# A change to a kernel

A Trainium2 kernel in raw Bass. Each change is traced through the code before it is run; then its result is given, and at the end why.

## The inputs

The reference program's inputs, by name, type and shape:

~~~text
L0_attn_x: float32 [4, 2048, 256]
L0_attn_Wq_down: float32 [256, 1024]
L0_attn_Wk_down: float32 [256, 1024]
L0_attn_Wv_down: float32 [256, 1024]
L0_attn_Wq_up_c: float32 [64, 8]
L0_attn_Wq_up_e: float32 [64, 8]
L0_attn_Wk_up_c: float32 [64, 8]
L0_attn_Wk_up_e: float32 [64, 8]
L0_attn_Wv_up: float32 [64, 16]
L0_attn_Wc: float32 [256, 256]
L0_ffn_Wr: float32 [256, 8]
L0_ffn_br: float32 [8]
L0_ffn_W1: float32 [8, 256, 512]
L0_ffn_b1: float32 [8, 512]
L0_ffn_W2: float32 [8, 512, 256]
L0_ffn_b2: float32 [8, 256]
~~~

## The kernel

This version passes the check below. Parts that the changes do not touch are left out, as marked.

~~~python
from contextlib import ExitStack
import math
import concourse.bass as bass
from concourse import mybir
P = 128
B, T, C = 4, 2048, 256
H, L, DH = 16, 64, 16
DHE = DH // 2
E, F = 8, 512
EPS = 1e-5
TB = 512
TILES = TB // P
CH = T // TB
NB = B * CH
QT = T // P
CC = C // P
HP = H // 2
GH = 4
HG = H // GH
NG = B * HG
VW = DH + 1
PARTS = 2
PRIMED = 1
ALU = mybir.AluOpType
ACT = mybir.ActivationFunctionType
AX = mybir.AxisListType
# ... lines 27 to 32 left out
    def __init__(self, engine, sem, base=0):
        self.engine, self.sem, self.base, self.n = engine, sem, base, 0
# ... lines 35 to 40 left out
        last = nc.vector.bn_stats(stats[:, j, :], x[:, j, :])
# ... lines 42 to 44 left out
        last = nc.vector.bn_aggr(mv[:, j, :], stats[:, j, :])
# ... lines 46 to 51 left out
    for _ in range(3):
# ... lines 53 to 66 left out
    nc.gpsimd.affine_select(out=ident[:, :], in_=ident[:, :], compare_op=ALU.not_equal, fill=1.0, base=0,
                            pattern=[[-1, P]], channel_multiplier=1).then_inc(sem, 1)
# ... lines 69 to 73 left out
    last = NB // 2 - 1
    body(NB - 2, 0, last, lambda: first(NB - 1, 1, last))
    body(NB - 1, 1, last, lambda: None)
def project(nc, x, downs, ups, rope_cos, rope_sin, parts_dram, v_dram):
    NDOWN = 3
    with ExitStack() as ctx:
        def sb(name, shape, dt):
            return ctx.enter_context(nc.sbuf_tensor(name, shape, dt))
        def sem(name):
            return ctx.enter_context(nc.semaphore(name))
        def bank(name):
            return ctx.enter_context(nc.psum_tensor(name, [P, 512], F32))
        ident = sb("ident1", [P, P], F32)
# ... lines 87 to 124 left out
        dve_alone = sem("dve_alone1")
        pool_alone = sem("pool_alone1")
# ... lines 127 to 212 left out
        def _(act):
# ... lines 214 to 223 left out
            def turn_rows(n, u, k):
                for a in range(CC):
                    act.wait_ge(xt_turned, CC * n + a + 1 + PRIMED)
                    nc.scalar.copy(xt_hi[:, u, a, :], ps_t[a][:, :]).then_inc(xt_hi_made, 1)
            def body(n, u, k, start_next):
                act.wait_ge(parts_out[u], k * (4 * 16) + 16 * PRIMED)
                act.wait_ge(v_stored[u], k * 16 + 16 * PRIMED)
                for i in range(2):
                    act.wait_ge(projected, 4 * n + i + 1)
                    nc.scalar.copy(parts[:, u, i, 0, :], ps_p[i][:, :]).then_inc(part1_made, 1)
                act.wait_ge(raw_read, 2 * n + PRIMED)
                for i in range(2):
                    act.wait_ge(projected, 4 * n + i + 3)
                    nc.scalar.copy(raw[:, i, :], ps_p[2 + i][:, :]).then_inc(raw_copied, 1)
                for j in range(2):
                    act.wait_ge(v_projected, 2 * n + j + 1)
                    for s in range(2):
                        last = nc.scalar.copy(
                            v_out[:, u, :, 2 * j + s, :, 0:DH],
                            ps_v[j][:, s * C:(s + 1) * C].rearrange("p (a h d) -> p a h d", a=HG, h=GH))
                    last.then_inc(v_copied, 1)
                start_next()
                for i in range(2):
                    act.wait_ge(turned_made, 2 * n + i + 1)
                    nc.scalar.copy(parts[:, u, 2 + i, 0, :], turned[:, i, :]).then_inc(part1_made, 1)
            pipeline(act, turn_rows, body)
        @block.vector
        def _(dve):
            for s in (raw_read, plain_made, xt_lo_made):
                dve.sem_inc(s, PRIMED)
            def fold_low():
                for m in range(NDOWN):
                    dve.wait_ge(w_hi_made, m + 1)
                    nc.vector.tensor_tensor(out=w_lo[:, m, :, :].rearrange("p a n -> p (a n)"), in0=ps_p[m][:, :],
                                            in1=w_hi[:, m, :, :].bitcast(F32).rearrange("p a n -> p (a n)"),
                                            op=ALU.subtract).then_inc(w_made, 1)
# ... lines 260 to 271 left out
            def body(n, u, k, start_next):
                for a in range(CC):
                    dve.wait_ge(xt_hi_made, CC * n + a + 1)
                    nc.vector.tensor_tensor(out=xt_lo[:, u, a, :], in0=ps_t[a][:, :],
                                            in1=xt_hi[:, u, a, :].bitcast(F32),
                                            op=ALU.subtract).then_inc(xt_lo_made, 1)
                start_next()
                dve.wait_ge(turned_split, 2 * n + PRIMED)
                dve.sem_inc(dve_alone, 1)
                for i in range(2):
                    dve.wait_ge(raw_copied, 2 * n + i + 1 + PRIMED)
                    dve.sem_inc(dve_alone, 1)
                    nc.vector.stream_shuffle(swapped[:, i, :], raw[:, i, :],
                                             [j ^ H for j in range(32)]).then_inc(swap_made, 1)
                    nc.vector.tensor_tensor(out=turned[:, i, :], in0=raw[:, i, :],
                                            in1=cos[:, bass.ds(n % CH * TB, TB)],
                                            op=ALU.mult).then_inc(raw_read, 1)
                for i in range(2):
                    dve.wait_ge(part1_made, 4 * n + i + 1)
                    nc.vector.tensor_tensor(out=parts[:, u, i, 1, :], in0=ps_p[i][:, :],
                                            in1=parts[:, u, i, 0, :].bitcast(F32),
                                            op=ALU.subtract).then_inc(plain_made, 1)
                for i in range(2):
                    dve.wait_ge(raw_read, 2 * n + i + 1 + PRIMED)
                    dve.wait_ge(sine_made, 2 * n + i + 1)
                    nc.vector.tensor_tensor(out=turned[:, i, :], in0=turned[:, i, :],
                                            in1=swapped[:, i, :], op=ALU.add).then_inc(turned_made, 1)
            pipeline(dve, normalise, body)
        @block.tensor
        def _(pe):
# ... lines 302 to 316 left out
            for m in range(NDOWN):
                for a in range(CC):
                    for pair in range(HP):
                        to = ps_p[m][:, a * C:(a + 1) * C]
                        if m < 2:
                            to = to.rearrange("p (f j h) -> p f j h", f=2, j=DHE)[:, :, :, 2 * pair:2 * pair + 2]
                        else:
                            to = to[:, pair * 2 * DH:(pair + 1) * 2 * DH]
                        last = nc.tensor.matmul(to, down_t[:, m, pair, a * P:(a + 1) * P],
# ... lines 326 to 328 left out
                                                skip_group_check=True)
                last.then_inc(folded, 1)
            pe.wait_ge(w_made, NDOWN)
            with pe.Fori(0, NB // 2) as k:
                for u in range(2):
# ... lines 334 to 336 left out
                    for a in range(CC):
                        for j in range(TILES):
                            last = nc.tensor.transpose(ps_t[a][:, j * P:(j + 1) * P],
                                                       xn[:, u, j, a * P:(a + 1) * P], ident[:, :])
                        last.then_inc(xt_turned, 1)
                    pe.wait_ge(xt_lo_made, CC * n + CC + PRIMED)
                    for i, (m, half) in enumerate(PROJ):
                        pe.wait_ge(plain_made if i < 2 else raw_copied, 2 * n + PRIMED)
                        for a in range(CC):
                            cols = slice(half * P, (half + 1) * P)
# ... lines 347 to 352 left out
                        for a in range(CC):
                            cols = slice(j * P, (j + 1) * P)
                            last = three_products(nc, ps_v[j // 2][:, (j % 2) * C:(j % 2 + 1) * C],
                                                  (xt_hi[:, u, a, cols], xt_lo[:, u, a, cols]),
                                                  (w_hi[:, 2, a, :], w_lo[:, 2, a, :]),
                                                  a == 0 and j % 2 == 0, a == CC - 1)
                        if j % 2:
                            last.then_inc(v_projected, 1)
STACK = 3 * DH
ROWS = STACK + PARTS
HALF_ROWS = 64
EARLY = 12
# ... lines 365 to 375 stand in the diff
    while at < len(pieces):
        n = 2 if len(groups) % 2 == 0 else 1
        groups.append(pieces[at:at + n])
        at += n
# ... lines 380 to 404 stand in the diff
        tile_free[tile], issued = start + max(width / clock, 110), start
# ... lines 406 to 427 stand in the diff
            return "columns" if kind == "sum" else "rows"
        def start_of(kind):
# ... lines 430 to 436 stand in the diff
        mode = m
        if kind == "max":
            e = maxes[at]
            at += 1
            plan.append(e)
# ... lines 442 to 453 stand in the diff
            plan.append(("scores", k))
            end = max(columns(h % 2, TB - STEP_LOW[step], ready[kind]) for step, h in groups[k])
            widths = [TB - STEP_LOW[step] for step, _ in groups[k]]
            for w in widths if len(set(widths)) > 1 else [sum(widths)]:
# ... lines 458 to 498 stand in the diff
        def sem(name):
            return ctx.enter_context(nc.semaphore(name))
        q_st = sb("q_st", [P, 2, 2, T], F32R)
        k_st = sb("k_st", [P, 2, 2, T], F32R)
        v_sb = sb("v_sb", [P, 2, QT, GH, VW], F32)
        prob = sb("prob", [P, PROBS * GH, TB], F32)
        out_sb = sb("out_sb", [P, CH, TB], F32)
        y_sb = sb("y_sb", [P, 2, TILES, GH, DH], F32)
        rec = sb("rec", [P, 2, TILES, GH], F32)
        ident = sb("ident2", [P, P], F32)
        causal = sb("causal", [P, TB], F32)
        junk = sb("junk", [P, SLOTS, 2, TB], F32)
        maxes = sb("maxes", [P, GH, QT, CH], F32)
        minus = sb("minus", [P, GH * EARLY], F32)
        minus_rows = sb("minus_rows", [GH * EARLY, PARTS, P], F32R)
        ps_s = [ctx.enter_context(nc.psum_tensor(f"ps_s{i}", [P, 2 - i, 512], F32)) for i in range(2)]
        ps_m = [ctx.enter_context(nc.psum_tensor(f"ps_m{i}", [P, 2, 512], F32)) for i in range(SLOTS)]
        ps_o = ctx.enter_context(nc.psum_tensor("ps_o", [P, 512], F32))
        ident_made = sem("ident_made2")
        causal_made = sem("causal_made")
        ones_made = sem("ones_made")
        maxes_clear = sem("maxes_clear")
        banks_clear = sem("banks_clear")
        loaded = sem("loaded")
        scores_made = sem("scores_made")
        exp_made = sem("exp_made")
        masked = sem("masked")
        summed = sem("summed")
# ... lines 527 to 535 stand in the diff
        high_made = sem("high_made")
        rows_out = sem("rows_out")
# ... lines 538 to 602 stand in the diff
            nc.gpsimd.memset(maxes[:, :, :, :], NEG).then_inc(maxes_clear, 1)
            nc.gpsimd.memset(causal[:, :], 0.0).then_inc(causal_made, 1)
            pool.wait_ge(causal_made, 1)
            nc.gpsimd.affine_select(out=causal[:, TB - P:TB], in_=causal[:, TB - P:TB], compare_op=ALU.is_ge,
                                    fill=NEG, base=0, pattern=[[-1, P]],
# ... lines 608 to 666 stand in the diff
                                                   ALU.max)
                w = piece_width(qt, kc)
                for i in range(2):
                    last = nc.vector.tensor_tensor_reduce(junk[:, slot, i, 0:w], bank[:, i, 0:w],
# ... lines 671 to 812 stand in the diff
SLOT_TILES = TOP * B * T // P + E
CLEAR = 8
def mix(nc, x, y_dram, wc, wr, br, w1, w2, w_sb, logits, xn_dram, x1_dram, xs_dram):
    w_hi, w_lo = w_sb
    with ExitStack() as ctx:
        def sb(name, shape, dt):
            return ctx.enter_context(nc.sbuf_tensor(name, shape, dt))
        def sem(name):
            return ctx.enter_context(nc.semaphore(name))
        def bank(name):
            return ctx.enter_context(nc.psum_tensor(name, [P, 512], F32))
        ident = sb("ident3", [P, P], F32)
# ... lines 825 to 830 left out
        yt = sb("yt", [P, 1, CC, TB], F32)
# ... lines 832 to 855 left out
        dve_alone = sem("dve_alone3")
        sp_alone = sem("sp_alone3")
        pool_alone = sem("pool_alone3")
        pe_alone = sem("pe_alone3")
# ... lines 860 to 894 left out
            def load(n, u):
                sp.dma_start(y_in[:, u, :, :], y_v[n, :, :, :]).then_inc(y_loaded[u], 16)
                sp.dma_start(x_in[:, u, :, :], x_v[n, :, :, :]).then_inc(y_loaded[u], 16)
# ... lines 898 to 940 left out
        def _(pool):
# ... lines 942 to 944 left out
            with pool.Fori(0, NB // 2) as k:
                def split(i):
                    chunk = W_PER_LOOP * k + (i % W_PER_LOOP) + (i // W_PER_LOOP) * (NB // 2 * W_PER_LOOP)
                    pool.wait_ge(raw_in, 16 * 2 * W_PER_LOOP * (k + 1))
                    pool.sem_inc(pool_alone, 1)
# ... lines 950 to 1049 left out
def dispatch(nc, logits, tile_numbers, slots, shares, expert_of, xn_dram, xs_dram):
    NT = NB * TILES
    with ExitStack() as ctx:
        def sb(name, shape, dt=F32):
            return ctx.enter_context(nc.sbuf_tensor(name, shape, dt))
        def sem(name):
            return ctx.enter_context(nc.semaphore(name))
# ... lines 1057 to 1069 left out
        tiles = sb("tiles", [P, E])
        ends = [sb(f"ends{i}", [P, E]) for i in range(2)]
        base = sb("base", [P, E])
        slot = sb("slot", [P, NT])
# ... lines 1074 to 1082 left out
        step = sem("gate_step")
# ... lines 1084 to 1090 left out
        pool_alone = sem("pool_alone4")
        sp_alone = sem("sp_alone4")
        dve_alone = sem("dve_alone4")
# ... lines 1094 to 1221 left out
        def sem(name):
            return ctx.enter_context(nc.semaphore(name))
# ... lines 1224 to 1227 left out
        ident = sb("ident5", [P, P])
        rows = sb("rows", [P, 2, C])
# ... lines 1230 to 1238 left out
        rows_in = [sem(f"rows_in{u}") for u in range(2)]
# ... lines 1240 to 1249 left out
        y_stored = [sem(f"ys_stored{u}") for u in range(2)]
        pe_alone = sem("pe_alone5")
        sp_alone = sem("sp_alone5")
        dve_alone = sem("dve_alone5")
# ... lines 1254 to 1270 left out
            def load(s, u):
                sp.dma_start(rows[:, u, :], xs_v[s, :, :]).then_inc(rows_in[u], 16)
# ... lines 1273 to 1421 left out
        def sem(name):
            return ctx.enter_context(nc.semaphore(name))
# ... lines 1424 to 1428 left out
        copied = sem("slots_copied6")
# ... lines 1430 to 1434 left out
        sp_alone, pool_alone, dve_alone = sem("sp_alone6"), sem("pool_alone6"), sem("dve_alone6")
# ... lines 1436 to 1441 left out
            def load(n, u):
                sp.dma_start(acc[:, u, :, :], x1_v[n, :, :, :]).then_inc(x1_in[u], 16)
# ... lines 1444 to 1482 left out
            def body(n, u, k, start_next):
                start_next()
                dve.wait_ge(x1_in[u], 16 * (k + 1))
                dve.sem_inc(dve_alone, 1)
                dve.wait_ge(shares_copied, n + 1)
                dve.sem_inc(dve_alone, 1)
                dve.wait_ge(gathered[u], GATHERS * (k + 1))
                dve.sem_inc(dve_alone, 1)
                for i in range(TOP):
                    for j in range(TILES):
                        last = nc.vector.scalar_tensor_tensor(
                            out=acc[:, u, j, :], in0=found[:, u, i, j, :], scalar=block_shares[:, u, i, j:j + 1],
                            in1=acc[:, u, j, :], op0=ALU.mult, op1=ALU.add)
                    if i == 0:
                        last.then_inc(half_made, 1)
                        dve.wait_ge(half_made, n + 1)
                        dve.sem_inc(dve_alone, 1)
                last.then_inc(acc_made, 1)
# ... lines 1501 to 1503 left out
    v_dram = nc.dram_tensor("v_dram", (HG, P, B * T // P, GH, VW), F32).ap()
    minus_dram = [nc.dram_tensor(f"minus_dram{late}", (PARTS, GH, n, P), F32).ap()
                  for late, n in enumerate((EARLY, QT - EARLY))]
    y_dram = nc.dram_tensor("y_dram", (B * T, C), F32).ap()
# ... lines 1508 to 1546 left out
~~~

## The check

Each version is built for the chip and then run in the instruction-level simulator with its race detector on. The run must end, and the outputs must be finite and agree with the reference within bounds. A version can fail by a data race, a semaphore race, a deadlock, NaN or inf, wrong values, a read of memory that it has not written, or a refusal by the build. The simulator fills memory that was never written with NaN and refuses most reads of bytes that still belong to an earlier tile.

## Change 1, to the kernel above

~~~diff
--- before.py
+++ after.py
@@ -365,11 +365,12 @@
 NEG = -3.0e38
 SLOTS = 2
 PROBS = 6
-AHEAD = 6
 DEEP = 4
+AHEAD = 2
 HOLD = {"max": -180, "scores": -300, "sum": 0, "turn_out": 0}
-STEP_LIST = [(c, kt) for c in range(CH) for kt in range((c + 1) * TILES)]
-STEP_LOW = [max(0, kt - c * TILES) * P for c, kt in STEP_LIST]
+STEP_LIST = [(w, c, kt) for w in range(NG) for c in range(CH) for kt in range((c + 1) * TILES)]
+STEP_LOW = [max(0, kt - c * TILES) * P for _, c, kt in STEP_LIST]
+NSTEP = len(STEP_LIST) // NG
 def score_groups():
     pieces = [(s, h) for s in range(len(STEP_LIST)) for h in range(GH)]
     groups, at = [], 0
@@ -380,25 +381,24 @@
     return groups
 def piece_width(qt, kc):
     return TB if kc < qt // TILES else (qt % TILES + 1) * P
-def attention_plan(groups):
-    def pieces(tiles):
-        return [("max", qt, pair, kc) for qt in tiles for pair in range(2) for kc in range(qt // TILES + 1)]
-    late = [e + (False,) for e in pieces(range(EARLY, QT))]
-    early = [e + (True,) for e in pieces(range(EARLY))]
-    late_ahead = [e[:4] + (True,) for e in late[:AHEAD]]
-    maxes = late[AHEAD:] + [("chain", True)] + early[:2] + [("turn_max", True)] + early[2:] + [
-        ("chain", False)] + late_ahead[:2] + [("turn_max", False)] + late_ahead[2:]
-    ring = 2
-    covers = [max(k for k, g in enumerate(groups) if any(s == step for step, _ in g))
-              for s in range(len(STEP_LIST))]
-    clock = 2.25
+def max_list():
+    turns = [(w, late) for w in range(NG) for late in (False, True)]
+    out = []
+    for i, (w, late) in enumerate(turns):
+        tiles = range(EARLY, QT) if late else range(EARLY)
+        pieces = [("max", w, qt, pair, kc) for qt in tiles for pair in range(2) for kc in range(qt // TILES + 1)]
+        turn = [("turn_max",) + turns[i - 1]] if i else []
+        out += pieces[:AHEAD] + turn + pieces[AHEAD:] + [("chain", w, late)]
+    return out + [("turn_max",) + turns[-1]]
+def attention_plan(groups, covers):
+    maxes = max_list()
+    clock = 2.4
     plan, mode, issued, tile_free = [], "rows", 0.0, [0.0, 0.0]
     vector = scalar = pool = 0.0
-    taken, exp_end = [0.0] * SLOTS, [0.0] * ring
-    outs, exp_done, masked = [], [], {}
+    taken, exp_end = [0.0] * SLOTS, [0.0] * 2
+    outs, exp_done, masked, rows = [], [], {}, {}
     k = s = at = 0
-    copied = rows_ready = 0.0
-    late_ready = math.inf
+    copied = chain_end = 0.0
     def columns(tile, width, ready):
         nonlocal issued
         start = max(tile_free[tile], ready + 127, issued)
@@ -406,22 +406,24 @@
         return tile_free[tile] + 159
     while k < len(groups) or s < len(STEP_LIST) or at < len(maxes) or outs:
         if at < len(maxes) and maxes[at][0] == "chain":
-            vector = rows_ready = max(taken[-1] + 30, vector - 85) + 354
+            vector = chain_end = max(taken[-1] + 30, vector - 85) + 354
             plan.append(maxes[at])
             at += 1
             continue
         ready = {}
         if at < len(maxes):
-            ready["max"] = max(taken[-SLOTS], rows_ready if maxes[at][0] == "turn_max" else 0.0) + 53
+            ready["max"] = max(taken[-SLOTS], chain_end if maxes[at][0] == "turn_max" else 0.0) + 53
         if k < len(groups):
             newest = groups[k][-1][0]
-            if newest < s + DEEP and (STEP_LIST[newest][0] < CH - 1 or late_ready < math.inf):
-                ready["scores"] = max(exp_end[-ring] + 53, late_ready if STEP_LIST[newest][0] == CH - 1 else 0.0)
-        if s < len(STEP_LIST) and k > covers[s]:
-            ready["sum"] = max(exp_done[covers[s]] + 53, masked.get(s, 0.0) + 60,
-                               copied + 53 if STEP_LIST[s][1] == 0 else 0.0)
+            w, c, _ = STEP_LIST[newest]
+            placed = rows.get((w, c == CH - 1))
+            if newest < s + DEEP and placed is not None:
+                ready["scores"] = max(exp_end[-2] + 53, placed)
+        if s < len(STEP_LIST) and k > covers[s][-1]:
+            ready["sum"] = max(exp_done[covers[s][-1]] + 53, masked.get(s, 0.0) + 60,
+                               copied + 53 if STEP_LIST[s][2] == 0 else 0.0)
         if outs:
-            ready["turn_out"] = max(copied, taken[-SLOTS]) + 53
+            ready["turn_out"] = max(outs[0][1], taken[-SLOTS]) + 53
         def mode_of(kind):
             if kind == "turn_out" or kind == "max" and maxes[at][0] == "turn_max":
                 return "whole"
@@ -430,7 +432,8 @@
             m = mode_of(kind)
             drained = issued if m == mode == "rows" else max(tile_free)
             return max(drained + (100 if m != mode else 0), ready[kind] + (127 if m == "rows" else 60))
-        kind = min(ready, key=lambda key: start_of(key) + HOLD[key])
+        hold = dict(HOLD, turn_out=-2000 if len(outs) > 1 else HOLD["turn_out"])
+        kind = min(ready, key=lambda key: start_of(key) + hold[key])
         start, m = start_of(kind), mode_of(kind)
         if m != "rows" or mode != "rows":
             tile_free[:], issued = [start, start], start
@@ -442,12 +445,11 @@
             if e[0] == "turn_max":
                 tile_free[:] = [start + 60, start + 60]
                 vector = max(start + 260, vector - 85) + 543
-                if e[1]:
-                    late_ready = vector + 6500
+                rows[e[1:]] = vector + 6500
             else:
-                w = piece_width(e[1], e[3])
+                w = piece_width(e[2], e[4])
                 end = max(columns(0, w, ready[kind]), columns(1, w, ready[kind]))
-                vector = max(end + 42, vector - 85) + (2 * w * 1.049 + 148 if e[3] < e[1] // TILES else
+                vector = max(end + 42, vector - 85) + (2 * w * 1.049 + 148 if e[4] < e[2] // TILES else
                                                        2 * (w * 1.045 + 152) - 83)
             taken.append(vector)
         elif kind == "scores":
@@ -458,41 +460,36 @@
                 scalar = max(end + 42, scalar - 108) + 0.834 * w + 170
             exp_end.append(scalar)
             exp_done.append(scalar)
-            for step, (c, kt) in enumerate(STEP_LIST):
-                if covers[step] == k and kt >= c * TILES:
-                    pool = masked[step] = max(scalar + 60, pool) + 816
+            for step, h in groups[k]:
+                if STEP_LIST[step][2] >= STEP_LIST[step][1] * TILES and h % 2:
+                    pool = masked[step] = max(scalar + 60, pool) + 408
             k += 1
         elif kind == "sum":
             plan.append(("sum", s))
             end = start + 4 * (TB - STEP_LOW[s]) / clock + 28
             tile_free[:], issued = [end, end], end
             if STEP_LOW[s] == (TILES - 1) * P:
-                outs.append(STEP_LIST[s][0])
                 scalar = copied = max(end + 217, scalar - 108) + 592
+                outs.append((s // NSTEP * CH + STEP_LIST[s][1], copied))
             s += 1
         else:
-            plan.append(("turn_out", outs.pop(0)))
+            plan.append(("turn_out", outs.pop(0)[0]))
             tile_free[:], issued = [start + 430, start + 430], start + 430
             vector = max(start + 630, vector - 85) + 700
             taken.append(vector)
-    return plan, early, late_ahead
+    return plan
 def attend(nc, parts_dram, v_dram, minus_dram, y_dram):
     GROUPS = score_groups()
-    PLAN, EARLY_PIECES, LATE_AHEAD = attention_plan(GROUPS)
-    NSTEP = len(STEP_LIST)
-    NGROUP = len(GROUPS)
-    COVERS = [[max(k for k, g in enumerate(GROUPS) if (s, h) in g) for h in range(GH)] for s in range(NSTEP)]
-    TAKES = ("max", "turn_max", "turn_out")
-    NRING = sum(e[0] in TAKES for e in PLAN)
-    NDIAG = 2 * QT
-    assert NRING % SLOTS == 0
-    NEARLY = len(EARLY_PIECES) + 1
-    RING0 = NEARLY + AHEAD
-    assert RING0 % SLOTS == 1
-    CHAIN_STEPS = 1
+    NPIECE = len(STEP_LIST) * GH
+    COVERS = [[0] * GH for _ in STEP_LIST]
+    for k, g in enumerate(GROUPS):
+        for s, h in g:
+            COVERS[s][h] = k
+    PLAN = attention_plan(GROUPS, COVERS)
     LOADS = 13
-    def freed(s):
-        return s - PROBS + 1 if s >= PROBS else max(q for q in range(NSTEP) if q % PROBS == s % PROBS) + 1 - NSTEP
+    DIAGS = [0]
+    for s, (_, c, kt) in enumerate(STEP_LIST):
+        DIAGS.append(DIAGS[-1] + (2 if kt >= c * TILES else 0))
     with ExitStack() as ctx:
         def sb(name, shape, dt):
             return ctx.enter_context(nc.sbuf_tensor(name, shape, dt))
@@ -527,9 +524,6 @@
         out_copied = sem("out_copied")
         y_stored = [sem(f"y_stored{i}") for i in range(2)]
         rec_made = sem("rec_made")
-        pe_alone = sem("pe_alone2")
-        dve_alone = sem("dve_alone2")
-        pool_alone = sem("pool_alone2")
         piece_made = sem("piece_made")
         piece_taken = sem("piece_taken")
         minus_made = sem("minus_made")
@@ -538,65 +532,57 @@
         rows_in = sem("rows_in")
         parts_v = parts_dram.rearrange("t s f j (g pr par) n -> t s f j g pr par n", pr=2, par=2)
         block = ctx.enter_context(nc.Block())
-        def windows(eng, body):
-            for w in range(NG):
-                body(w, w % 2, w == NG - 1)
-        def plan_of(last):
+        def plan_with_ring():
             ring = 0
             for e in PLAN:
-                if last and (e[0] == "max" and e[4] or e[0] in ("chain", "turn_max") and not e[1]):
-                    continue
                 yield e, ring
-                ring += e[0] in TAKES
+                ring += e[0] in ("max", "turn_max", "turn_out")
+        def turn_number(w, late):
+            return 2 * w + (1 if late else 0)
         @block.sync
         def _(sp):
-            for i in range(2):
-                sp.sem_inc(y_stored[i], 16 * PRIMED)
-            sp.sem_inc(rows_in, 32 * PRIMED)
-            def load(g, u):
-                b, hg = g // HG, g % HG
+            def load(g):
+                b, hg, u = g // HG, g % HG, g % 2
                 for i, (of_q, of_k) in enumerate(((0, 0), (0, 1), (1, 0))):
                     for par in range(2):
                         rows = slice(par * HALF_ROWS + i * DH, par * HALF_ROWS + (i + 1) * DH)
                         for to, t, of in ((q_st, 0, of_q), (k_st, 1, of_k)):
                             sp.dma_start(to[rows, u, :, :].bitcast(F32),
-                                         parts_v[t, of, :, :, bass.ds(hg, 1), :, par, bass.ds(b * T, T)].rearrange(
+                                         parts_v[t, of, :, :, hg:hg + 1, :, par, b * T:(b + 1) * T].rearrange(
                                              "f j g pr n -> (f j) (g pr) n")).then_inc(loaded, 16)
                 sp.dma_start(v_sb[:, u, :, :, :].rearrange("p k h d -> p (k h d)"),
-                             v_dram[hg, :, bass.ds(b * QT, QT), :, :].rearrange("p k h d -> p (k h d)")
+                             v_dram[hg, :, b * QT:(b + 1) * QT, :, :].rearrange("p k h d -> p (k h d)")
                              ).then_inc(loaded, 16)
-            def place_minus(u, late, number):
+            def place_minus(w, late):
                 lo, n = (EARLY, QT - EARLY) if late else (0, EARLY)
                 sp.dma_start(minus_dram[late][:, :, :, :].rearrange("s h k n -> (h k) s n"),
                              minus_rows[0:GH * n, :, :].bitcast(F32)).then_inc(rows_out, 16)
-                sp.wait_ge(rows_out, 16 * number)
+                sp.wait_ge(rows_out, 16 * (turn_number(w, late) + 1))
                 from_v = minus_dram[late].rearrange("s (pr par) k n -> s pr par (k n)", par=2)
                 for par in range(2):
                     rows = slice(par * HALF_ROWS + STACK, par * HALF_ROWS + ROWS)
-                    sp.dma_start(q_st[rows, u, :, lo * P:(lo + n) * P].bitcast(F32),
+                    sp.dma_start(q_st[rows, w % 2, :, lo * P:(lo + n) * P].bitcast(F32),
                                  from_v[:, :, par, :]).then_inc(rows_in, 16)
             sp.wait_ge(ones_made, 2)
-            load(0, 0)
-            sp.wait_ge(piece_taken, NEARLY + SLOTS * PRIMED)
-            place_minus(0, False, 1)
-            def body(w, u, last):
-                if not last:
-                    sp.wait_ge(summed, NSTEP * w + PROBS * PRIMED)
-                    load(w + 1, 1 - u)
-                for e, ring in plan_of(last):
-                    if e[0] == "turn_max":
-                        sp.wait_ge(piece_taken, RING0 + NRING * w + ring + 1 + SLOTS * PRIMED)
-                        place_minus(u if e[1] else 1 - u, e[1], 2 * w + (2 if e[1] else 3))
-                    elif e[0] == "turn_out":
-                        c = e[1]
-                        sp.wait_ge(piece_taken, RING0 + NRING * w + ring + 1 + SLOTS * PRIMED)
-                        to = y_dram[bass.ds((w // HG) * T + c * TB, TB), bass.ds((w % HG) * (GH * DH), GH * DH)]
-                        sp.dma_start(to.rearrange("(j p) n -> p j n", p=P),
-                                     y_sb[:, c % 2, :, :, :].rearrange("p j h d -> p j (h d)")
-                                     ).then_inc(y_stored[c % 2], 16)
-            windows(sp, body)
+            load(0)
+            load(1)
+            for e, ring in plan_with_ring():
+                if e[0] == "turn_max":
+                    sp.wait_ge(piece_taken, ring + 1)
+                    place_minus(e[1], e[2])
+                elif e[0] == "turn_out":
+                    w, c = e[1] // CH, e[1] % CH
+                    sp.wait_ge(piece_taken, ring + 1)
+                    to = y_dram[(w // HG) * T + c * TB:(w // HG) * T + (c + 1) * TB,
+                                (w % HG) * (GH * DH):(w % HG + 1) * (GH * DH)]
+                    sp.dma_start(to.rearrange("(j p) n -> p j n", p=P),
+                                 y_sb[:, c % 2, :, :, :].rearrange("p j h d -> p j (h d)")
+                                 ).then_inc(y_stored[c % 2], 16)
+                elif e[0] == "sum" and (e[1] + 1) % NSTEP == 0 and (e[1] + 1) // NSTEP + 1 < NG:
+                    sp.wait_ge(summed, e[1] + 1)
+                    load((e[1] + 1) // NSTEP + 1)
             for i in range(2):
-                sp.wait_ge(y_stored[i], 16 * (NG * CH // 2 + PRIMED))
+                sp.wait_ge(y_stored[i], 16 * (NG * CH // 2))
         @block.gpsimd
         def _(pool):
             make_identity(nc, pool, ident, ident_made)
@@ -608,59 +594,48 @@
                                     channel_multiplier=1).then_inc(causal_made, 1)
             pool.wait_ge(causal_made, 2)
             nc.gpsimd.memset(k_st[32:64, :, :, :].bitcast(F32), 1.0).then_inc(ones_made, 1)
-            def body(w, u, last):
-                diag = 0
-                for s, (c, kt) in enumerate(STEP_LIST):
-                    r = kt - c * TILES
-                    if r < 0:
-                        continue
-                    for pair in range(2):
-                        pool.wait_ge(exp_made, NGROUP * w + COVERS[s][2 * pair + 1] + 1 + 2 * PRIMED)
-                        pool.sem_inc(pool_alone, 1)
-                        at = (s % PROBS) * GH + 2 * pair
-                        tile = prob[:, at:at + 2, r * P:(r + 1) * P]
-                        nc.gpsimd.affine_select(out=tile, in_=tile, compare_op=ALU.is_ge, fill=0.0, base=0,
-                                                pattern=[[0, 2], [1, P]],
-                                                channel_multiplier=-1).then_inc(masked, 1)
-                        diag += 1
-                assert diag == NDIAG
-            windows(pool, body)
+            for s, (_, c, kt) in enumerate(STEP_LIST):
+                r = kt - c * TILES
+                if r < 0:
+                    continue
+                for pair in range(2):
+                    pool.wait_ge(exp_made, COVERS[s][2 * pair + 1] + 1)
+                    at = (s % PROBS) * GH + 2 * pair
+                    tile = prob[:, at:at + 2, r * P:(r + 1) * P]
+                    nc.gpsimd.affine_select(out=tile, in_=tile, compare_op=ALU.is_ge, fill=0.0, base=0,
+                                            pattern=[[0, 2], [1, P]], channel_multiplier=-1).then_inc(masked, 1)
         @block.scalar
         def _(act):
-            act.sem_inc(exp_made, 2 * PRIMED)
-            act.sem_inc(out_copied, PRIMED)
-            def body(w, u, last):
-                for e, _ in plan_of(last):
-                    if e[0] == "scores":
-                        k = e[1]
-                        bank = ps_s[k % 2]
-                        act.wait_ge(summed, NSTEP * w + freed(GROUPS[k][-1][0]) + PROBS * PRIMED)
-                        act.wait_ge(scores_made, NGROUP * w + k + 1)
-                        at = (GROUPS[k][0][0] % PROBS) * GH + GROUPS[k][0][1]
-                        lows = [STEP_LOW[s] for s, _ in GROUPS[k]]
-                        if len(lows) == 2 and lows[0] != lows[1]:
-                            for i, lo in enumerate(lows):
-                                last_exp = nc.scalar.activation(prob[:, at + i, lo:TB], bank[:, i, lo:TB], ACT.Exp,
-                                                                scale=DH ** -0.5)
-                        else:
-                            n, lo = len(lows), lows[0]
-                            last_exp = nc.scalar.activation(prob[:, at:at + n, lo:TB], bank[:, 0:n, lo:TB], ACT.Exp,
+            for e in PLAN:
+                if e[0] == "scores":
+                    k = e[1]
+                    bank = ps_s[k % 2]
+                    newest = GROUPS[k][-1][0]
+                    if newest >= PROBS:
+                        act.wait_ge(summed, newest - PROBS + 1)
+                    act.wait_ge(scores_made, k + 1)
+                    at = (GROUPS[k][0][0] % PROBS) * GH + GROUPS[k][0][1]
+                    lows = [STEP_LOW[s] for s, _ in GROUPS[k]]
+                    if len(lows) == 2 and lows[0] != lows[1]:
+                        for i, lo in enumerate(lows):
+                            last_exp = nc.scalar.activation(prob[:, at + i, lo:TB], bank[:, i, lo:TB], ACT.Exp,
                                                             scale=DH ** -0.5)
-                        last_exp.then_inc(exp_made, 1)
-                    elif e[0] == "sum" and STEP_LIST[e[1]][1] == (STEP_LIST[e[1]][0] + 1) * TILES - 1:
-                        s = e[1]
-                        act.wait_ge(summed, NSTEP * w + s + 1 + PROBS * PRIMED)
-                        nc.scalar.copy(out_sb[:, STEP_LIST[s][0], :], ps_o[:, :]).then_inc(out_copied, 1)
-            windows(act, body)
+                    else:
+                        n, lo = len(lows), lows[0]
+                        last_exp = nc.scalar.activation(prob[:, at:at + n, lo:TB], bank[:, 0:n, lo:TB], ACT.Exp,
+                                                        scale=DH ** -0.5)
+                    last_exp.then_inc(exp_made, 1)
+                elif e[0] == "sum" and STEP_LOW[e[1]] == (TILES - 1) * P:
+                    act.wait_ge(summed, e[1] + 1)
+                    nc.scalar.copy(out_sb[:, STEP_LIST[e[1]][1], :], ps_o[:, :]).then_inc(out_copied, 1)
         @block.vector
         def _(dve):
-            dve.sem_inc(piece_taken, SLOTS * PRIMED)
             nc.vector.memset(ps_o[:, :], 0.0).then_inc(banks_clear, 1)
             nc.vector.memset(k_st[96:128, :, :, :].bitcast(F32), 1.0).then_inc(ones_made, 1)
             dve.wait_ge(causal_made, 2)
             dve.wait_ge(maxes_clear, 1)
             def take(e, slot):
-                _, qt, pair, kc = e[:4]
+                _, _, qt, pair, kc = e
                 bank = ps_m[slot]
                 if kc < qt // TILES:
                     return nc.vector.tensor_reduce(maxes[:, 2 * pair:2 * pair + 2, qt, kc], bank[:, :, :], AX.X,
@@ -671,142 +646,108 @@
                                                           causal[:, TB - w:TB], 1.0, NEG, ALU.add, ALU.max,
                                                           maxes[:, 2 * pair + i, qt, kc:kc + 1])
                 return last
-            def collect(late):
-                lo, n = (EARLY, QT - EARLY) if late else (0, EARLY)
-                m = minus[:, 0:GH * n].rearrange("p (h n) -> p h n", h=GH)
-                nc.vector.tensor_reduce(m, maxes[:, :, lo:lo + n, :], AX.X, ALU.max,
-                                        negate=True).then_inc(minus_made, 1)
-            def copy_minus(bank, late, number):
-                n = GH * (QT - EARLY if late else EARLY)
-                nc.vector.tensor_copy(minus_rows[0:n, 0, :], bank[0:n, 0, 0:P]).then_inc(high_made, 1)
-                dve.wait_ge(high_made, number)
-                nc.vector.tensor_tensor(out=minus_rows[0:n, 1, :], in0=bank[0:n, 0, 0:P],
-                                        in1=minus_rows[0:n, 0, :].bitcast(F32),
-                                        op=ALU.subtract).then_inc(piece_taken, 1)
-            for i, e in enumerate(EARLY_PIECES):
-                dve.wait_ge(piece_made, i + 1)
-                take(e, i % SLOTS).then_inc(piece_taken, 1)
-            dve.wait_ge(piece_taken, len(EARLY_PIECES) + SLOTS * PRIMED)
-            collect(False)
-            dve.wait_ge(piece_made, NEARLY)
-            copy_minus(ps_m[len(EARLY_PIECES) % SLOTS], False, 1)
-            for i, e in enumerate(LATE_AHEAD, NEARLY):
-                dve.wait_ge(piece_made, i + 1)
-                take(e, i % SLOTS).then_inc(piece_taken, 1)
-            def body(w, u, last):
-                for e, ring in plan_of(last):
-                    n = RING0 + NRING * w + ring
-                    slot = (RING0 + ring) % SLOTS
-                    if e[0] == "max":
-                        dve.wait_ge(piece_made, n + 1)
-                        if e[3] == e[1] // TILES:
-                            dve.sem_inc(dve_alone, 1)
-                        take(e, slot).then_inc(piece_taken, 1)
-                    elif e[0] == "chain":
-                        dve.wait_ge(piece_taken, n + SLOTS * PRIMED)
-                        collect(e[1])
-                    elif e[0] == "turn_max":
-                        dve.wait_ge(piece_made, n + 1)
-                        k = 2 * w + (1 if e[1] else 2)
-                        dve.wait_ge(rows_in, 32 * k + 32 * PRIMED)
-                        copy_minus(ps_m[slot], e[1], k + 1)
-                    elif e[0] == "turn_out":
-                        c = e[1]
-                        src = ps_m[slot][:, 0, :].rearrange("p (j h d) -> p j h d", j=TILES, h=GH)
-                        dve.wait_ge(piece_made, n + 1)
-                        nc.vector.reciprocal(rec[:, c % 2, :, :], src[:, :, :, DH]).then_inc(rec_made, 1)
-                        dve.wait_ge(rec_made, CH * w + c + 1)
-                        dve.wait_ge(y_stored[c % 2], 16 * (2 * w + c // 2) + 16 * PRIMED)
-                        nc.vector.tensor_tensor(out=y_sb[:, c % 2, :, :, :], in0=src[:, :, :, 0:DH],
-                                                in1=rec[:, c % 2, :, :].unsqueeze(3).broadcast_to([P, TILES, GH, DH]),
-                                                op=ALU.mult).then_inc(piece_taken, 1)
-            windows(dve, body)
+            for e, ring in plan_with_ring():
+                slot = ring % SLOTS
+                if e[0] == "max":
+                    dve.wait_ge(piece_made, ring + 1)
+                    take(e, slot).then_inc(piece_taken, 1)
+                elif e[0] == "chain":
+                    lo, n = (EARLY, QT - EARLY) if e[2] else (0, EARLY)
+                    m = minus[:, 0:GH * n].rearrange("p (h n) -> p h n", h=GH)
+                    dve.wait_ge(piece_taken, ring)
+                    nc.vector.tensor_reduce(m, maxes[:, :, lo:lo + n, :], AX.X, ALU.max,
+                                            negate=True).then_inc(minus_made, 1)
+                elif e[0] == "turn_max":
+                    j = turn_number(e[1], e[2])
+                    n = GH * (QT - EARLY if e[2] else EARLY)
+                    bank = ps_m[slot]
+                    dve.wait_ge(piece_made, ring + 1)
+                    if j:
+                        dve.wait_ge(rows_in, 32 * j)
+                    nc.vector.tensor_copy(minus_rows[0:n, 0, :], bank[0:n, 0, 0:P]).then_inc(high_made, 1)
+                    dve.wait_ge(high_made, j + 1)
+                    nc.vector.tensor_tensor(out=minus_rows[0:n, 1, :], in0=bank[0:n, 0, 0:P],
+                                            in1=minus_rows[0:n, 0, :].bitcast(F32),
+                                            op=ALU.subtract).then_inc(piece_taken, 1)
+                elif e[0] == "turn_out":
+                    c, made = e[1] % 2, e[1] // 2
+                    src = ps_m[slot][:, 0, :].rearrange("p (j h d) -> p j h d", j=TILES, h=GH)
+                    dve.wait_ge(piece_made, ring + 1)
+                    nc.vector.reciprocal(rec[:, c, :, :], src[:, :, :, DH]).then_inc(rec_made, 1)
+                    dve.wait_ge(rec_made, e[1] + 1)
+                    if made:
+                        dve.wait_ge(y_stored[c], 16 * made)
+                    nc.vector.tensor_tensor(out=y_sb[:, c, :, :, :], in0=src[:, :, :, 0:DH],
+                                            in1=rec[:, c, :, :].unsqueeze(3).broadcast_to([P, TILES, GH, DH]),
+                                            op=ALU.mult).then_inc(piece_taken, 1)
         @block.tensor
         def _(pe):
-            pe.sem_inc(summed, PROBS * PRIMED)
             pe.wait_ge(ident_made, 2)
             pe.wait_ge(ones_made, 2)
             pe.wait_ge(banks_clear, 1)
             def half(par, rows):
                 return slice(par * HALF_ROWS, par * HALF_ROWS + rows)
-            def piece(e, bank, u):
-                _, qt, pair, kc = e[:4]
-                w = piece_width(qt, kc)
-                for i in range(2):
-                    last = nc.tensor.matmul(bank[:, i, 0:w], q_st[half(i, STACK), u, pair, qt * P:(qt + 1) * P],
-                                            k_st[half(i, STACK), u, pair, kc * TB:kc * TB + w], start=True, stop=True)
-                return last
-            def turn_max(bank, late):
-                n = GH * (QT - EARLY if late else EARLY)
-                return nc.tensor.transpose(bank[0:n, 0, 0:P], minus[:, 0:n], ident[:, :])
-            pe.wait_ge(loaded, LOADS * 16)
-            for i, e in enumerate(EARLY_PIECES):
-                pe.wait_ge(piece_taken, i + 1)
-                piece(e, ps_m[i % SLOTS], 0).then_inc(piece_made, 1)
-            pe.wait_ge(minus_made, 1)
-            pe.wait_ge(piece_taken, len(EARLY_PIECES) + 1)
-            turn_max(ps_m[len(EARLY_PIECES) % SLOTS], False).then_inc(piece_made, 1)
-            for i, e in enumerate(LATE_AHEAD, NEARLY):
-                pe.wait_ge(piece_taken, i + 1)
-                piece(e, ps_m[i % SLOTS], 0).then_inc(piece_made, 1)
-            def body(w, u, last):
-                ahead = False
-                late_waited = False
-                for e, ring in plan_of(last):
-                    n = RING0 + NRING * w + ring
-                    slot = (RING0 + ring) % SLOTS
-                    if e[0] == "scores":
-                        k = e[1]
-                        if k == 0:
-                            pe.wait_ge(rows_in, 32 * (2 * w + 1) + 32 * PRIMED)
-                        if STEP_LIST[GROUPS[k][-1][0]][0] == CH - 1 and not late_waited:
-                            pe.wait_ge(rows_in, 32 * (2 * w + 2) + 32 * PRIMED)
-                            late_waited = True
-                        pe.wait_ge(exp_made, NGROUP * w + (k - 1 if k else 0) + 2 * PRIMED)
-                        for i, (s, h) in enumerate(GROUPS[k]):
-                            c, kt = STEP_LIST[s]
-                            lo = STEP_LOW[s]
-                            mm = nc.tensor.matmul(ps_s[k % 2][:, i, lo:TB],
-                                                  k_st[half(h % 2, ROWS), u, h // 2, kt * P:(kt + 1) * P],
-                                                  q_st[half(h % 2, ROWS), u, h // 2, c * TB + lo:(c + 1) * TB],
+            loads_seen = rows_seen = 0
+            for e, ring in plan_with_ring():
+                slot = ring % SLOTS
+                if e[0] == "scores":
+                    k = e[1]
+                    w, c, _ = STEP_LIST[GROUPS[k][-1][0]]
+                    placed = turn_number(w, c == CH - 1) + 1
+                    if placed > rows_seen:
+                        pe.wait_ge(rows_in, 32 * placed)
+                        rows_seen = placed
+                    if k >= 2:
+                        pe.wait_ge(exp_made, k - 1)
+                    for i, (s, h) in enumerate(GROUPS[k]):
+                        w, c, kt = STEP_LIST[s]
+                        lo = STEP_LOW[s]
+                        mm = nc.tensor.matmul(ps_s[k % 2][:, i, lo:TB],
+                                              k_st[half(h % 2, ROWS), w % 2, h // 2, kt * P:(kt + 1) * P],
+                                              q_st[half(h % 2, ROWS), w % 2, h // 2, c * TB + lo:(c + 1) * TB],
+                                              start=True, stop=True)
+                    mm.then_inc(scores_made, 1)
+                elif e[0] == "sum":
+                    s = e[1]
+                    w, c, kt = STEP_LIST[s]
+                    r = kt - c * TILES
+                    lo = STEP_LOW[s]
+                    if kt == 0 and w + c > 0:
+                        pe.wait_ge(out_copied, CH * w + c)
+                    pe.wait_ge(exp_made, COVERS[s][GH - 1] + 1)
+                    if r >= 0:
+                        pe.wait_ge(masked, DIAGS[s + 1])
+                    for h in range(GH):
+                        mm = nc.tensor.matmul(ps_o[32 * h:32 * h + VW, lo:TB], v_sb[:, w % 2, kt, h, :],
+                                              prob[:, (s % PROBS) * GH + h, lo:TB], start=(kt == 0),
+                                              stop=(r == TILES - 1), skip_group_check=True)
+                    mm.then_inc(summed, 1)
+                else:
+                    if e[0] == "chain":
+                        continue
+                    if ring >= SLOTS:
+                        pe.wait_ge(piece_taken, ring - SLOTS + 1)
+                    if e[0] == "max":
+                        _, w, qt, pair, kc = e
+                        if w + 1 > loads_seen:
+                            pe.wait_ge(loaded, LOADS * 16 * (w + 1))
+                            loads_seen = w + 1
+                        wide = piece_width(qt, kc)
+                        for i in range(2):
+                            mm = nc.tensor.matmul(ps_m[slot][:, i, 0:wide],
+                                                  q_st[half(i, STACK), w % 2, pair, qt * P:(qt + 1) * P],
+                                                  k_st[half(i, STACK), w % 2, pair, kc * TB:kc * TB + wide],
                                                   start=True, stop=True)
-                        mm.then_inc(scores_made, 1)
-                    elif e[0] == "sum":
-                        s = e[1]
-                        c, kt = STEP_LIST[s]
-                        r = kt - c * TILES
-                        lo = STEP_LOW[s]
-                        if kt == 0:
-                            pe.wait_ge(out_copied, CH * w + c + PRIMED)
-                        pe.wait_ge(exp_made, NGROUP * w + COVERS[s][GH - 1] + 1 + 2 * PRIMED)
-                        if r >= 0:
-                            pe.wait_ge(masked, NDIAG * w + 2 * (c * TILES + r) + 2)
-                        for h in range(GH):
-                            mm = nc.tensor.matmul(ps_o[32 * h:32 * h + VW, lo:TB], v_sb[:, u, kt, h, :],
-                                                  prob[:, (s % PROBS) * GH + h, lo:TB], start=(kt == 0),
-                                                  stop=(r == TILES - 1), skip_group_check=True)
-                        mm.then_inc(summed, 1)
-                    elif e[0] == "turn_out":
-                        c = e[1]
-                        pe.wait_ge(out_copied, CH * w + c + 1 + PRIMED)
-                        pe.wait_ge(piece_taken, n + 1)
-                        pe.sem_inc(pe_alone, 1)
+                    elif e[0] == "turn_max":
+                        n = GH * (QT - EARLY if e[2] else EARLY)
+                        pe.wait_ge(minus_made, turn_number(e[1], e[2]) + 1)
+                        mm = nc.tensor.transpose(ps_m[slot][0:n, 0, 0:P], minus[:, 0:n], ident[:, :])
+                    else:
+                        pe.wait_ge(out_copied, e[1] + 1)
                         for j in range(TILES):
                             mm = nc.tensor.transpose(ps_m[slot][:, 0, j * P:(j + 1) * P],
-                                                     out_sb[:, c, j * P:(j + 1) * P], ident[:, :])
-                        mm.then_inc(piece_made, 1)
-                    elif e[0] == "max":
-                        if e[4] and not ahead:
-                            pe.wait_ge(loaded, LOADS * 16 * (w + 2))
-                            ahead = True
-                        pe.wait_ge(piece_taken, n + 1)
-                        piece(e, ps_m[slot], 1 - u if e[4] else u).then_inc(piece_made, 1)
-                    elif e[0] == "turn_max":
-                        pe.wait_ge(minus_made, 2 * w + (2 if e[1] else 3))
-                        pe.wait_ge(piece_taken, n + 1)
-                        pe.sem_inc(pe_alone, 1)
-                        turn_max(ps_m[slot], e[1]).then_inc(piece_made, 1)
-            windows(pe, body)
+                                                     out_sb[:, e[1] % CH, j * P:(j + 1) * P], ident[:, :])
+                    mm.then_inc(piece_made, 1)
 WCH = 512
 W_PER_LOOP = 2
 TOP = 2
~~~

### Trace

1. Hunks in order.
- Constants and lists: `AHEAD` goes from 6 to 2. `STEP_LIST` now spans all NG=16 windows as (w, c, kt), with `NSTEP` = 40.
- `max_list` and `attention_plan` make one plan over all windows, with new `rows`, `outs` and `chain_end` models.
- `attend`: `COVERS` and `DIAGS` become global; `freed`, `RING0` and `NRING` go.
- Semaphores `pe_alone`, `dve_alone` and `pool_alone` go, as do all primed increments in this phase.
- Sync: `load(g)` fills q_st, k_st and v_sb half g % 2 and increments `loaded`; `place_minus`, the stores and the load timing follow the plan.
- Pool, Scalar, Vector and Tensor bodies: the same operations, with counts from the global indices.

2. Do removed priming and counts agree? `piece_taken` was primed to SLOTS and waited at n + 1. It is now unprimed, and PE waits `ring - SLOTS + 1` only if ring >= 2. Ring 2 waits for 1, the taking of ring 0 in the same bank. Vector waits `piece_made` at ring + 1. `exp_made` was primed 2; group k now waits k - 1 for k >= 2, so k=2 waits for exp 0, which used ps_s0. `summed` on Scalar is newest - 6 + 1: step 6 waits for 1, which frees slot 0. `out_copied` at kt == 0 is CH*w + c, skipped for the very first chunk. The counts agree.

3. Does masking count correctly? `DIAGS` adds 2 per diagonal step, so `DIAGS[1]` = 2 and `DIAGS[4]` = 8. One window has 16 diagonal steps, 32 increments. Pool walks steps in order and PE sums in order. `COVERS[s][3] + 1` on `exp_made` covers all four heads. The reuse of a prob slot by Scalar waits for `summed`, which itself follows `masked`. This closes.

4. Can the plan put PE ahead of a load, causing deadlock? Load w+2 is issued after the sum of window w's last step. A max piece of window w+2 waits `LOADS * 16 * (w + 3)` on PE, so it must follow that sum in the plan. Vector model cost per window: early pieces 24 full at about 1222 and 24 diagonal averaging about 890, some 50 us; late pieces 24 full and 8 diagonal, some 36 us. The c=3 exponentials of window w need about 28 us, after 6.5 us of placement. They finish during the early maxima of w+1, well before the maxima of w+2. The estimate argues against deadlock, though no line enforces it.

5. Are the minus rows safe? `chain` waits `piece_taken` at ring, so the maxima are written and the preceding `turn_max` has finished with `minus`. `turn_max` on PE waits `minus_made` at turn_number + 1. Vector waits `rows_in` at 32*j before rewriting `minus_rows`, so both placement DMAs of turn j-1 have landed, and the earlier `rows_out` wait covers the DRAM copy. Placement j follows `piece_taken`, which follows that wait, so increments of two turns never mix on `rows_in`. The late rows go to columns 1536 and up, while earlier chunks read below 1536; rows 48 and 49 are outside the 48-row stack that the max matmuls read. Scores wait `32 * placed`. Closed by these lines.

6. Now the loads. Sync runs
`load(0)`
`load(1)`
back to back, after `sp.wait_ge(ones_made, 2)`. Each issues 12 + 1 = 13 DMAs with `.then_inc(loaded, 16)`, so 208 per load and 416 in all. The first PE max piece has w = 0 and `loads_seen` = 0, so it waits `loaded` at 13 * 16 * 1 = 208, then reads `q_st[half(i, STACK), 0, ...]` and k_st. Is 208 met only by load 0?

7. Nothing on Sync stands between the two loads; no wait on `loaded` exists there. Twenty-six DMAs are in flight on one semaphore. The Trainium skill's DMA page says completion is not FIFO per issuing engine, that intermediate counts do not tell which bytes landed, and that two in-flight DMAs sharing one semaphore can let the lower wait pass on the later one's early completions. Thus 208 may consist of, say, 12 DMAs of load 0 and one of load 1, or of a mix of per-engine increments. The last load-0 DMA, possibly a q_st or k_st slice, may still be writing when PE reads.

8. Did the earlier version have it? There `load(0, 0)` was followed by a wait on `piece_taken` at NEARLY + SLOTS, which the Vector engine can reach only after PE passed `loaded` at 208. `load(w + 1, 1 - u)` came after that. So that sequencing was carried by the removed wait `sp.wait_ge(piece_taken, NEARLY + SLOTS * PRIMED)`, and the new `load(1)` line drops it. The race is present on every schedule as an ambiguous wait.

9. Are later loads likewise mixed? Load 2 waits `summed` at 40. By the plan, PE's first window-1 max, which waits 416, comes before that sum, since early maxima of window 1 run while late scores of window 0 proceed. So by then loads 0 and 1 have landed, and 624 is met only with load 2. The fault is confined to the start.

10. Output side. `turn_out` c = e[1] % 2, made = e[1] // 2, and Vector waits `16 * made` on `y_stored[c]`, so one store per parity is in flight. The final wait is 16 * 32 = 512 for 64 stores split in two. `out_sb` chunk reuse a window later relies on plan order, with the -2000 hold pushing `turn_out` forward when two are pending. The removed `*_alone` increments were waited on by no printed line here. Operand shapes and engines are unchanged.

11. Weighing: the certain fault is at the first wait on `loaded`, where increments of load 0 and load 1 can both make up 208. A detector should flag the wait itself as met by different increments; the same defect could instead be named as a data race on q_st or k_st. Deadlock from plan order is a smaller possibility. The forecast is a semaphore race on `loaded`.

Verdict before the run: it fails with a semaphore race (chance of passing: 6 in 100).

### Result

The version failed with a semaphore race.

~~~text
SemaphoreRace: PE (I-11663) waits for semaphore $140 loaded >= 208, which can be met by SP (I-1167) (incremented it to 16), SP (I-1168) (incremented it to 32), SP (I-1169) (incremented it to 48), SP (I-1170) (incremented it to 64), SP (I-1171) (incremented it to 80), SP (I-1172) (incremented it to 96), SP (I-1173) (incremented it to 112), SP (I-1174) (incremented it to 128), SP (I-1175) (incremented it to 144), SP (I-1176) (incremented it to 160), SP (I-1177) (incremented it to 176), SP (I-1178) (incremented it to 192), SP (I-1179) (incremented it to 208) and also by SP (I-1180) (incremented it to 224), SP (I-1181) (incremented it to 240), SP (I-1182) (incremented it to 256), SP (I-1183) (incremented it to 272), SP (I-1184) (incremented it to 288), SP (I-1185) (incremented it to 304), SP (I-1186) (incremented it to 320), SP (I-1187) (incremented it to 336), SP (I-1188) (incremented it to
~~~

## Trying a fix

Steps 6 to 8 hold this fault: PE I-11663's wait `loaded >= 208` counts load 0 (I-1167 to I-1179), while load 1 (I-1180 onward; message cut) can also meet it. Each `load(g)` has to wait for all earlier loads first; inside `load`, one line covers every call.

~~~diff
--- before.py
+++ after.py
@@ -544,4 +544,6 @@
             def load(g):
                 b, hg, u = g // HG, g % HG, g % 2
+                if g:
+                    sp.wait_ge(loaded, LOADS * 16 * g)
                 for i, (of_q, of_k) in enumerate(((0, 0), (0, 1), (1, 0))):
                     for par in range(2):
~~~

`load(1)` now starts after Sync has seen 208, so its increments are ordered after all thirteen that PE counts; later loads gain the same order at 416, 624 and so on. Each new wait needs only DMAs that Sync has already issued, so it cannot deadlock by itself. The remaining risk is a fault the first message hid, chiefly the plan order between window maxima and the load after the sum. The counts traced there agree, so a pass is likely. Chance of passing: 84 in 100.

The patched version passed the check.

The pass confirms that the added wait removes the semaphore race and that the check sees no second fault in the plan's order; the patched version was not run on a chip. The patch cures the fault. It gives up the overlap of loads 0 and 1 at the start. The try's sentence that each `load(g)` has to wait for all earlier loads asks too much: later loads were already ordered behind PE's waits, so one wait on `loaded` between `load(0)` and `load(1)` would also do.

## Why change 1 failed

An increment that a wait on DMAs' increments does not count is safe only when it is ordered after that wait or after the increments that the wait counted. Before the change the first holds: Vector could bring `piece_taken` to the count Sync awaited only once PE had passed its wait on `loaded`. The Trainium skill's DMA page gives the hazard behind the rule and reports stale reads measured, so a chip could start the matmuls on q_st or k_st bytes that have not landed.

The trace in hindsight. The forecast of change 1 was right. Steps 6 and 7 decided it and hold, and step 8 correctly found the removed wait that had protected the order. Step 4 rested on an estimate of engine times for the plan's order, and said so; step 9 also took the plan's order without running it. The patched version leaves the printed plan untouched, so its pass settles the deadlock doubt of step 4 and the out_sb reuse of step 10 for the simulator. It does not test step 9, because Sync itself now waits for the earlier loads before each new one. That step rests on `max_list`, which puts the `turn_max` of a window's late rows, and so its last scores and sums, after the first `AHEAD` pieces of the next window.

To carry over. When a change issues two groups of DMAs back to back on one semaphore, look for the wait that used to separate them: a count below the sum of both groups can then be met by either, so the wait has to take the sum, or the second group has to start after the first has landed or after the wait that counts it, or the groups have to count on separate semaphores.
